# Pacing of the vector engine against the row gathers in the layer 2 edge stage

A Trainium2 kernel in raw Bass, reviewed for correctness before it was run.

## The reference

~~~python
import numpy as np
import jax
import jax.numpy as jnp
def _softmax(x, axis=-1):
    return jax.nn.softmax(x, axis=axis)
def _gelu(x):
    return jax.nn.gelu(x, approximate=True)
def _silu(x):
    return jax.nn.silu(x)
def _sigmoid(x):
    return jax.nn.sigmoid(x)
def _layernorm(x, axis=-1, eps=1e-05):
    m = jnp.mean(x, axis=axis, keepdims=True)
    v = jnp.var(x, axis=axis, keepdims=True)
    return (x - m) / jnp.sqrt(v + eps)
def _scatter_add(tgt, idx, src, axis=0):
    return tgt.at[idx].add(src)
def _segment_sum(src, seg, n):
    return jax.ops.segment_sum(src, seg, n)
kernel_name = 'mk_gnn_preln_d4_gnn_r32_2cb539'
def setup_inputs(seed: int=0):
    np.random.seed(seed)
    _w = jnp.asarray
    def _rec_inputs():
        import jax
        import jax.numpy as jnp
        _gk = jax.random.key(seed)
        x = -0.0003713 + 1 * jax.random.normal(jax.random.fold_in(_gk, 1), (3125, 128), jnp.float32)
        src = jax.random.randint(jax.random.fold_in(_gk, 2), (50000,), 0, 3125, jnp.int32)
        dst = jax.random.randint(jax.random.fold_in(_gk, 3), (50000,), 0, 3125, jnp.int32)
        _o = jnp.argsort(dst, stable=True)
        src = src[_o]
        dst = dst[_o]
        edge_weight = jax.random.uniform(jax.random.fold_in(_gk, 13), (50000,), jnp.float32, 0.0, 1)
        return (x, src, dst, edge_weight)
    x, src, dst, edge_weight = _rec_inputs()
    def _L0_gnn_setup():
        import jax, jax.numpy as jnp
        import numpy as np
        N_NODES = 3125
        N_EDGES = 50000
        DIM_IN = 128
        DIM_OUT = 128
        key = jax.random.key(seed)
        k1, k2, k3, k4, k5, k6 = jax.random.split(key, 6)
        stdv = 1.0 / np.sqrt(DIM_OUT)
        inputs = {'input': jax.random.normal(k1, (N_NODES, DIM_IN), dtype=jnp.float32), 'edge_src': jax.random.randint(k2, (N_EDGES,), 0, N_NODES, dtype=jnp.int32), 'edge_dst': jax.random.randint(k3, (N_EDGES,), 0, N_NODES, dtype=jnp.int32), 'edge_weight': jax.random.uniform(k4, (N_EDGES,), dtype=jnp.float32), 'weight': jax.random.uniform(k5, (DIM_IN, DIM_OUT), dtype=jnp.float32, minval=-stdv, maxval=stdv), 'bias': jax.random.uniform(k6, (DIM_OUT,), dtype=jnp.float32, minval=-stdv, maxval=stdv)}
        return inputs
    _L0_gnn_all = _L0_gnn_setup()
    _L0_gnn_in = {k: v for k, v in _L0_gnn_all.items() if k in ('weight', 'bias')}
    del _L0_gnn_all
    def _L1_gnn_setup():
        import jax, jax.numpy as jnp
        import numpy as np
        N = 3125
        E = 25000
        D = 128
        OUT = 128
        key = jax.random.key(seed)
        k = jax.random.split(key, 6)
        x = jax.random.normal(k[0], (N, D), dtype=jnp.float32)
        edge_index = jax.random.randint(k[1], (2, E), 0, N, dtype=jnp.int64)
        Wl = jax.random.normal(k[2], (D, OUT), dtype=jnp.float32) / np.sqrt(D)
        bl = jax.random.normal(k[3], (OUT,), dtype=jnp.float32) * 0.01
        Wr = jax.random.normal(k[4], (D, OUT), dtype=jnp.float32) / np.sqrt(D)
        br = jax.random.normal(k[5], (OUT,), dtype=jnp.float32) * 0.01
        return {'x': x, 'edge_index': edge_index, 'Wl': Wl, 'bl': bl, 'Wr': Wr, 'br': br}
    _L1_gnn_all = _L1_gnn_setup()
    _L1_gnn_in = {k: v for k, v in _L1_gnn_all.items() if k in ('Wl', 'bl', 'Wr', 'br')}
    del _L1_gnn_all
    def _L2_gnn_setup():
        import jax, jax.numpy as jnp
        import numpy as np
        N, E, D, H, LAYERS = (50000, 25000, 128, 8, 2)
        LRELU_ALPHA = 0.2
        def _seg_softmax(logits, seg, n):
            m = jax.ops.segment_max(logits, seg, num_segments=n)
            z = jnp.exp(logits - m[seg])
            s = jax.ops.segment_sum(z, seg, num_segments=n)
            return z / jnp.maximum(s[seg], 1e-16)
        def _gat_layer(x, src, dst, W, a_src, a_dst, concat):
            n = x.shape[0]
            outs = []
            for h in range(W.shape[0]):
                Wh = x @ W[h]
                es = Wh @ a_src[h]
                ed = Wh @ a_dst[h]
                e = jax.nn.leaky_relu(es[src] + ed[dst], LRELU_ALPHA)
                att = _seg_softmax(e, dst, n)
                out = jax.ops.segment_sum(att[:, None] * Wh[src], dst, num_segments=n)
                outs.append(out)
            if concat:
                return jax.nn.elu(jnp.concatenate(outs, axis=-1))
            return jnp.mean(jnp.stack(outs, axis=0), axis=0)
        def _rel_gcn_layer(x, src, dst, w, W):
            n = x.shape[0]
            deg = jax.ops.segment_sum(w, dst, num_segments=n)
            norm = w / jnp.maximum(deg[dst], 1e-16)
            h = x @ W
            agg = jax.ops.segment_sum(norm[:, None] * h[src], dst, num_segments=n)
            return jax.nn.relu(agg)
        key = jax.random.key(seed)
        ks = jax.random.split(key, 12)
        s = 1.0 / np.sqrt(D)
        return {'x': jax.random.normal(ks[0], (N, D), dtype=jnp.float32), 'edge_index': jax.random.randint(ks[1], (2, E), 0, N, dtype=jnp.int64), 'edge_weight': jax.random.uniform(ks[2], (E,), dtype=jnp.float32), 'gat_W0': jax.random.normal(ks[3], (H, D, D // H), dtype=jnp.float32) * s, 'gat_a0_src': jax.random.normal(ks[4], (H, D // H), dtype=jnp.float32) * s, 'gat_a0_dst': jax.random.normal(ks[5], (H, D // H), dtype=jnp.float32) * s, 'gat_W1': jax.random.normal(ks[6], (H, D, D), dtype=jnp.float32) * s, 'gat_a1_src': jax.random.normal(ks[7], (H, D), dtype=jnp.float32) * s, 'gat_a1_dst': jax.random.normal(ks[8], (H, D), dtype=jnp.float32) * s, 'gcn_W0': jax.random.normal(ks[9], (D, D), dtype=jnp.float32) * s, 'gcn_W1': jax.random.normal(ks[10], (D, D), dtype=jnp.float32) * s}
    _L2_gnn_all = _L2_gnn_setup()
    _L2_gnn_in = {k: v for k, v in _L2_gnn_all.items() if k in ('gat_W0', 'gat_a0_src', 'gat_a0_dst', 'gat_W1', 'gat_a1_src', 'gat_a1_dst', 'gcn_W0', 'gcn_W1')}
    del _L2_gnn_all
    def _L3_gnn_setup():
        import jax, jax.numpy as jnp
        import numpy as np
        STEP = 10
        def _diffusion(x, edge_index, t):
            N = x.shape[0]
            self_loop = jnp.arange(N, dtype=edge_index.dtype)
            row = jnp.concatenate([edge_index[0], self_loop])
            col = jnp.concatenate([edge_index[1], self_loop])
            deg = jax.ops.segment_sum(jnp.ones_like(col, x.dtype), col, num_segments=N)
            dinv = deg ** (-0.5)
            norm = dinv[row] * dinv[col]
            t_norm = jax.nn.softmax(t, axis=0)
            def step(h, _):
                h = jax.ops.segment_sum(norm[:, None] * h[row], col, num_segments=N)
                return (h, h)
            _, hs = jax.lax.scan(step, x, None, length=STEP - 1)
            return t_norm[0] * x + jnp.einsum('kf,knf->nf', t_norm[1:], hs)
        key = jax.random.key(seed)
        k1, k2, k3, k4, k5 = jax.random.split(key, 5)
        N, E, F_in, F_out, K = (50000, 18750, 128, 128, 1)
        x = jax.random.normal(k1, (N, F_in), dtype=jnp.float32)
        edge_index = jax.random.randint(k2, (2, E), 0, N, dtype=jnp.int64)
        t = jax.random.normal(k3, (STEP, F_in), dtype=jnp.float32) * 0.1
        glorot = lambda k, shape: jax.random.uniform(k, shape, jnp.float32, -1.0, 1.0) * jnp.sqrt(6.0 / (shape[-2] + shape[-1]))
        init_weight = glorot(k4, (K, F_in, F_out))
        root_weight = glorot(k5, (1, K, F_in, F_out))
        bias = jnp.zeros((1, K, 1, F_out), dtype=jnp.float32)
        return {'x': x, 'edge_index': edge_index, 't': t, 'init_weight': init_weight, 'root_weight': root_weight, 'bias': bias}
    _L3_gnn_all = _L3_gnn_setup()
    _L3_gnn_in = {k: v for k, v in _L3_gnn_all.items() if k in ('t', 'init_weight', 'root_weight', 'bias')}
    del _L3_gnn_all
    return {'x': x, 'src': src, 'dst': dst, 'edge_weight': edge_weight, 'L0_gnn_weight': _L0_gnn_in['weight'], 'L0_gnn_bias': _L0_gnn_in['bias'], 'L1_gnn_Wl': _L1_gnn_in['Wl'], 'L1_gnn_bl': _L1_gnn_in['bl'], 'L1_gnn_Wr': _L1_gnn_in['Wr'], 'L1_gnn_br': _L1_gnn_in['br'], 'L2_gnn_gat_W0': _L2_gnn_in['gat_W0'], 'L2_gnn_gat_a0_src': _L2_gnn_in['gat_a0_src'], 'L2_gnn_gat_a0_dst': _L2_gnn_in['gat_a0_dst'], 'L2_gnn_gat_W1': _L2_gnn_in['gat_W1'], 'L2_gnn_gat_a1_src': _L2_gnn_in['gat_a1_src'], 'L2_gnn_gat_a1_dst': _L2_gnn_in['gat_a1_dst'], 'L2_gnn_gcn_W0': _L2_gnn_in['gcn_W0'], 'L2_gnn_gcn_W1': _L2_gnn_in['gcn_W1'], 'L3_gnn_t': _L3_gnn_in['t'], 'L3_gnn_init_weight': _L3_gnn_in['init_weight'], 'L3_gnn_root_weight': _L3_gnn_in['root_weight'], 'L3_gnn_bias': _L3_gnn_in['bias']}
def reference(x, src, dst, edge_weight, L0_gnn_weight, L0_gnn_bias, L1_gnn_Wl, L1_gnn_bl, L1_gnn_Wr, L1_gnn_br, L2_gnn_gat_W0, L2_gnn_gat_a0_src, L2_gnn_gat_a0_dst, L2_gnn_gat_W1, L2_gnn_gat_a1_src, L2_gnn_gat_a1_dst, L2_gnn_gcn_W0, L2_gnn_gcn_W1, L3_gnn_t, L3_gnn_init_weight, L3_gnn_root_weight, L3_gnn_bias):
    import jax
    import jax.numpy as jnp
    def _L0_gnn_ref(input, edge_src, edge_dst, edge_weight, weight, bias):
        import jax, jax.numpy as jnp
        import numpy as np
        N_NODES = 3125
        N_EDGES = 50000
        DIM_IN = 128
        DIM_OUT = 128
        support = jnp.matmul(input, weight)
        gathered = support[edge_src] * edge_weight[:, None]
        output = jax.ops.segment_sum(gathered, edge_dst, num_segments=input.shape[0])
        return output + bias
    def _L1_gnn_ref(x, edge_index, Wl, bl, Wr, br):
        import jax, jax.numpy as jnp
        import numpy as np
        N = 3125
        E = 25000
        D = 128
        OUT = 128
        n = x.shape[0]
        tgt = edge_index[0]
        nbr = edge_index[1]
        agg_sum = jax.ops.segment_sum(x[nbr], tgt, num_segments=n)
        deg = jax.ops.segment_sum(jnp.ones((edge_index.shape[1],), x.dtype), tgt, num_segments=n)
        agg = agg_sum / jnp.maximum(deg, 1.0)[:, None]
        out = jax.nn.relu(x @ Wl + bl + agg @ Wr + br)
        norm = jnp.linalg.norm(out, axis=1, keepdims=True) + 1e-06
        return out / norm
    def _L2_gnn_ref(x, edge_index, edge_weight, gat_W0, gat_a0_src, gat_a0_dst, gat_W1, gat_a1_src, gat_a1_dst, gcn_W0, gcn_W1):
        import jax, jax.numpy as jnp
        import numpy as np
        N, E, D, H, LAYERS = (50000, 25000, 128, 8, 2)
        LRELU_ALPHA = 0.2
        def _seg_softmax(logits, seg, n):
            m = jax.ops.segment_max(logits, seg, num_segments=n)
            z = jnp.exp(logits - m[seg])
            s = jax.ops.segment_sum(z, seg, num_segments=n)
            return z / jnp.maximum(s[seg], 1e-16)
        def _gat_layer(x, src, dst, W, a_src, a_dst, concat):
            n = x.shape[0]
            outs = []
            for h in range(W.shape[0]):
                Wh = x @ W[h]
                es = Wh @ a_src[h]
                ed = Wh @ a_dst[h]
                e = jax.nn.leaky_relu(es[src] + ed[dst], LRELU_ALPHA)
                att = _seg_softmax(e, dst, n)
                out = jax.ops.segment_sum(att[:, None] * Wh[src], dst, num_segments=n)
                outs.append(out)
            if concat:
                return jax.nn.elu(jnp.concatenate(outs, axis=-1))
            return jnp.mean(jnp.stack(outs, axis=0), axis=0)
        def _rel_gcn_layer(x, src, dst, w, W):
            n = x.shape[0]
            deg = jax.ops.segment_sum(w, dst, num_segments=n)
            norm = w / jnp.maximum(deg[dst], 1e-16)
            h = x @ W
            agg = jax.ops.segment_sum(norm[:, None] * h[src], dst, num_segments=n)
            return jax.nn.relu(agg)
        src, dst = (edge_index[0], edge_index[1])
        gat_params = [(gat_W0, gat_a0_src, gat_a0_dst), (gat_W1, gat_a1_src, gat_a1_dst)]
        gcn_params = [gcn_W0, gcn_W1]
        x1, x2 = (x, x)
        for i in range(LAYERS):
            W, a_s, a_d = gat_params[i]
            x1 = _gat_layer(x1, src, dst, W, a_s, a_d, concat=i != LAYERS - 1)
            x2 = _rel_gcn_layer(x2, src, dst, edge_weight, gcn_params[i])
        return jnp.maximum(x1, x2)
    def _L3_gnn_ref(x, edge_index, t, init_weight, root_weight, bias):
        import jax, jax.numpy as jnp
        import numpy as np
        STEP = 10
        def _diffusion(x, edge_index, t):
            N = x.shape[0]
            self_loop = jnp.arange(N, dtype=edge_index.dtype)
            row = jnp.concatenate([edge_index[0], self_loop])
            col = jnp.concatenate([edge_index[1], self_loop])
            deg = jax.ops.segment_sum(jnp.ones_like(col, x.dtype), col, num_segments=N)
            dinv = deg ** (-0.5)
            norm = dinv[row] * dinv[col]
            t_norm = jax.nn.softmax(t, axis=0)
            def step(h, _):
                h = jax.ops.segment_sum(norm[:, None] * h[row], col, num_segments=N)
                return (h, h)
            _, hs = jax.lax.scan(step, x, None, length=STEP - 1)
            return t_norm[0] * x + jnp.einsum('kf,knf->nf', t_norm[1:], hs)
        y = _diffusion(x, edge_index, t)
        out = jnp.einsum('nf,kfg->kng', y, init_weight)
        out = out + jnp.einsum('nf,kfg->kng', y, root_weight[0])
        out = out + bias[0]
        out = jax.nn.relu(out)
        return out.mean(axis=0)
    edge_index = jnp.stack([src, dst])
    h = jnp.maximum(_layernorm(x, axis=-1), 0.0)
    x = x + _L0_gnn_ref(h, src, dst, edge_weight, L0_gnn_weight, L0_gnn_bias)
    h = jnp.maximum(_layernorm(x, axis=-1), 0.0)
    x = x + _L1_gnn_ref(h, edge_index, L1_gnn_Wl, L1_gnn_bl, L1_gnn_Wr, L1_gnn_br)
    h = jnp.maximum(_layernorm(x, axis=-1), 0.0)
    x = x + _L2_gnn_ref(h, edge_index, edge_weight, L2_gnn_gat_W0, L2_gnn_gat_a0_src, L2_gnn_gat_a0_dst, L2_gnn_gat_W1, L2_gnn_gat_a1_src, L2_gnn_gat_a1_dst, L2_gnn_gcn_W0, L2_gnn_gcn_W1)
    h = jnp.maximum(_layernorm(x, axis=-1), 0.0)
    x = x + _L3_gnn_ref(h, edge_index, L3_gnn_t, L3_gnn_init_weight, L3_gnn_root_weight, L3_gnn_bias)
    return x
_drawn_inputs = setup_inputs
def setup_inputs(seed=0):
    import zlib
    import numpy as np
    out = dict(_drawn_inputs(seed))
    spreads = {'L3_gnn_bias': (0.0, 0.317)}
    factors = {'L0_gnn_bias': 2.738,
     'L1_gnn_bl': 200.0,
     'L1_gnn_br': 200.0,
     'L2_gnn_gat_a0_src': 198.825,
     'L2_gnn_gat_a0_dst': 200.0,
     'L2_gnn_gat_a1_src': 200.0,
     'L2_gnn_gat_a1_dst': 200.0,
     'L3_gnn_t': 43.495,
     'L1_gnn_Wr': 2.679,
     'L1_gnn_Wl': 4.204}
    for name, (base, spread) in spreads.items():
        noise = np.random.default_rng([zlib.crc32(name.encode()), seed]).standard_normal(out[name].shape)
        drawn = base * np.exp(spread * noise) if base else spread * noise
        out[name] = jnp.asarray(drawn.astype(out[name].dtype))
    for name, factor in factors.items():
        out[name] = (out[name] * factor).astype(out[name].dtype)
    return out
~~~

## The kernel before

This version passed the check below.

Parts that the change does not touch are left out, as marked.

~~~python
from contextlib import ExitStack
import concourse.bass as bass
from concourse import mybir
F32, BF16 = mybir.dt.float32, mybir.dt.bfloat16
F32R = mybir.dt.float32r
I32, U32, I16 = mybir.dt.int32, mybir.dt.uint32, mybir.dt.int16
ALU = mybir.AluOpType
ACT = mybir.ActivationFunctionType
AX_X = mybir.AxisListType.X
AX_XY = mybir.AxisListType.XY
P = 128
D = 128
N = 3125
NB = -(-N // P)
NP = NB * P
E = 50000
NC = 392
WIN = 16
H = 8
BC = 8
NBATCH = NC // BC
BIG = 1e30
STEPS = 10
GUARD = 5000
WORDS = 53200
CW = NB * NP // 2
SMALL, LARGE = 2.0 ** -110, 2.0 ** 110
# ... lines 28 to 88 left out
def build(nc, a, out):
    ctx = ExitStack()
    with ctx:
        sem = lambda name: ctx.enter_context(nc.semaphore(name))
        arena_at = -(-nc.sbuf_base // 32) * 32
        arena = ctx.enter_context(nc.sbuf_tensor("arena", [P, WORDS], F32))
        banks = ctx.enter_context(nc.psum_tensor("banks", [P, 8, 512], F32))
# ... lines 96 to 112 left out
        def dram(name, shape, dt=F32):
            return nc.dram_tensor(name, shape, dt).ap()
# ... lines 115 to 138 left out
        SRC = keep.get([NC], I32)
        REL = keep.get([NC])
        WT = keep.get([NC])
        FI = keep.get([NC], I32)
        SHARED = keep.get([NC])
        FLAG = keep.get([1], I32)
        keep_end = keep.word
        C = at(0, [NB, NP], BF16)
        CF = at(0, [CW])
        ACC0 = at(keep_end, [NP])
        AGG = at(keep_end, [NP])
        odeg = at(keep_end + NP + NB * 3 * D // 2, [NB])
        ACC = at(0, [H + 1, NP])
        ACC2 = at(0, [2, NP])
        SACC = at(keep_end, [NP], parts=3 * (H + 1))
# ... lines 154 to 174 left out
        NG = len(groups())
# ... lines 176 to 188 left out
        T = NC // P + 1
# ... lines 190 to 232 left out
        def setup():
# ... lines 234 to 239 left out
            FB = s0.get([NC])
# ... lines 241 to 409 left out
        CUTS = [0, 5, 10, 15, 20, NB]
        PIECES_SAVED = 16 * (len(CUTS) - 1)
        ADJ = PIECES_SAVED + 16
        loops_made, l1_counted = sem("loops_made"), sem("l1_counted")
        loops_at = 51200
        NLOW = 12
        QUAD = 4
# ... lines 417 to 425 left out
        TURN = 27
        NCOUNTED = NB - 2
# ... lines 428 to 441 left out
        NODES = [Node(b) for b in range(NB)]
        FIRST_LATE = next(b for b in range(NB) if NODES[b].slot + 32 > NC)
        QUARTERS = [(b, q) for b in range(FIRST_LATE) for q in range(NLOW // QUAD)]
        def layer0_edges(early):
            s2 = Space(at, L0_at)
            R, RX, RBANK = L0_RING, 4, 4
            W1 = WIN + 1
            CC = NB * W1
            CS = W1 + CC
            G = s2.get([R, D])
            BY_HI_D = s2.get([RX, CC + 3], BF16)
            BY_LO = s2.get([RX, P], BF16)
            SH = s2.get([4, NB + 1])
            S = s2.get([2, BC, W1])
            columns = s2.get([CC + 1], I16)
            LO, KEY = s2.get([NC]), s2.get([NC])
            STEP = s2.get([NC], I32)
# ... lines 459 to 462 left out
            LOI, HII, HI = temp.get([NC], I32), temp.get([NC], I32), temp.get([NC])
            CT = [at(CT_at + k * QUAD * P // 2, [QUAD * P], BF16) for k in range(2)]
            windows_in = lambda c: banks[:, c % RBANK, 0:CS].rearrange("p (b w) -> p b w", w=W1)
            OUT = banks[:, 7, 0:D]
# ... lines 467 to 474 left out
            LAST = max(NC + 3, max(n.slot for n in NODES) + 17)
# ... lines 476 to 765 left out
        def layer1_sums(begin, early):
            early.weights = node_weights.use(early.landed)
            AHEAD = 6
            ONE = NB - 1
# ... lines 770 to 778 left out
            CT = [at(CT_at, [QUAD * P], BF16), at(CT_at + QUAD * P // 2, [QUAD * P], BF16), at(CT3_at, [QUAD * P], BF16)]
# ... lines 780 to 880 left out
        def layer1_nodes(begin):
            X = at(keep_end + NP, [NB, D])
# ... lines 883 to 983 left out
        def layer1_tables(begin, early):
            ROW = 2 * D + 2 * H
            GR = groups()
# ... lines 987 to 1191 left out
        def scores(i, turn, Hn, V, ES, space, begin):
            K = D // H if i == 0 else D
# ... lines 1194 to 1246 left out
        def layer2_tables0(begin):
            H2 = at(keep_end, [NB, D])
            space = Space(at, keep_end + NP)
            V, ES = space.get([2 * H]), space.get([NB, 2 * H])
# ... lines 1251 to 1261 left out
        e2_dst = [sem(f"e2_dst{k}") for k in range(2)]
        e2_zero, e2_onehot, e2_dstf, e2_turned, e2_ot = sem("e2_zero"), sem("e2_onehot"), sem("e2_dstf"), sem("e2_turned"), sem("e2_ot")
        e2_differ, e2_flags, e2_bd, e2_edm = sem("e2_differ"), sem("e2_flags"), sem("e2_bd"), sem("e2_edm")
        e2_sum, e2_z, e2_zt, e2_ztc, e2_fw, e2_bw = sem("e2_sum"), sem("e2_z"), sem("e2_zt"), sem("e2_ztc"), sem("e2_fw"), sem("e2_bw")
        e2_ex, e2_m1, e2_m2, e2_less, e2_exp, e2_back, e2_a = (sem(f"e2_{k}") for k in ("ex", "m1", "m2", "less", "exp", "back", "a"))
        e2_spread, e2_mm, e2_kept, e2_shared, e2_acc, e2_sacc = (sem(f"e2_{k}") for k in ("spread", "mm", "kept", "shared", "acc", "sacc"))
        e2_windows = sem("e2_windows")
        of_windows = [sem(f"e2_windows{k}") for k in range(3)]
        e2_hi, e2_rest, e2_mid, e2_split = (sem(f"e2_{k}") for k in ("hi", "rest", "mid", "split"))
        SLOTS, AFTER, LEAD, PER = 10, 11, 2, 3
        def layer2_edges(i, begin, nodes):
            table, row = value_table if i == 0 else gat1_table, 2 * D + H
            acc, GROUPS = (ACC2, 2) if i == 0 else (ACC, H + 1)
            space = Space(at, node_at)
            RB = 5
            RING = RB * BC
            G = at(ring_at, [RING, row])
            R4, R3, RS, RE, RO = 4, 3, 7, 3, 5
            OH = [space.get([BC, WIN + 1], BF16) for _ in range(RO)]
            OHW = [space.get([BC * WIN], BF16) for _ in range(2)]
            OT = [space.get([P]) for _ in range(2)]
            EDR = [space.get([H]) for _ in range(RE)]
            BD = [space.get([BC, H]) for _ in range(2)]
            DLI = [space.get([P + 2], I32, 64) for _ in range(2)]
            DLF = [space.get([P + 2], parts=64) for _ in range(2)]
            EQ = [space.get([P + 1], parts=64) for _ in range(2)]
            MF, MN = ([space.get([P], parts=64) for _ in range(R3)] for _ in range(2))
            Z = [space.get([64]) for _ in range(2)]
            ZT = [space.get([P], parts=64) for _ in range(R3)]
            FW = space.get([P], parts=64)
            ML = [space.get([P], parts=64) for _ in range(R4)]
            MM = space.get([P], parts=64)
            DF = [space.get([P], parts=64) for _ in range(2)]
            A = [space.get([BC, H + 1]) for _ in range(R3)]
            if i:
                S = [space.get([H + 1, WIN + 1]) for _ in range(RS)]
            else:
                OHF, OHV = ([space.get([BC, WIN + 1]) for _ in range(R3)] for _ in range(2))
            AP = [space.get([BC, 3, H + 1], BF16) for _ in range(R3)]
            RST = space.get([BC, H + 1])
            SH = [space.get([GROUPS]) for _ in range(2)]
            SHW = [space.get([1], parts=3 * (H + 1)) for _ in range(2)]
            assert space.word <= end_weights_at
            HS = PER * WIN + 1
            PS = GROUPS * HS
            NGR = -(-NC // PER)
            last_of = lambda g: min(PER * g + PER, NC) - 1
            NBK = 4 if i else 5
            bank_of = lambda c: (4, 5, 6, 1, 7)[c // PER % NBK]
            sums_in = lambda c: banks[:, bank_of(c), 0:PS].rearrange("p (h w) -> p h w", w=HS)[:, :, c % PER * WIN:c % PER * WIN + WIN + 1]
            weights_in = lambda c: banks[0:3 * (H + 1), bank_of(c), PS + c % PER * WIN:PS + c % PER * WIN + WIN + 1]
            nb0, nc0, ng0, sh0 = i * NBATCH, i * NC, i * NGR, i * (NGR - 1)
            before = lambda ring, k: len(range(k, NBATCH, ring)) if i else 0
            of_rows = gathered[0:RB]
            rows0 = [16 * len(range(k, NC, L0_RING)) + 16 * BC * before(RB, k) for k in range(RB)]
            windows0 = [16 * BC * before(RE, k) for k in range(RE)]
            chunk_at = {SLOTS * (b + 2) + AFTER + j * SLOTS // BC: b * BC + j for b in range(NBATCH) for j in range(BC)}
            sums_at = {s + LEAD: c for s, c in chunk_at.items()}
            def pool(e):
                begin(e)
                e.wait_ge(adj_saved, ADJ)
                for b in range(NBATCH):
                    for c in range(BC * b, BC * b + BC):
                        if c >= RING:
                            e.wait_ge(e2_mm, nc0 + c - RING + 1)
                        gather(e, G[:, c % RING, :], table, SRC[:, c:c + 1]).then_inc(of_rows[b % RB], 16)
            def g_landed(e, b):
                e.wait_ge(of_rows[b % RB], rows0[b % RB] + 16 * BC * (b // RB + 1))
            def sp(e):
                begin(e)
                first = Windows(e, FI, f"e2w_{i}")
                for b in range(NBATCH):
                    if i and b == RE:
                        nodes.begin_sp(e)
                    if i:
                        for g in nodes.sp_at(b):
                            nodes.x_store(e, g)
                            nodes.x_load(e, g + 1)
                    if b >= RE:
                        e.wait_ge(e2_bd, nb0 + b - RE + 1)
                    first.load(b * BC)
                    for j in range(BC):
                        e.dma_start(EDR[b % RE][j * WIN:(j + 1) * WIN, :], first.rows(ed_table[i], b * BC + j)).then_inc(of_windows[b % RE], 16)
                    ap = bass.AP(tensor=dst_flat.tensor, offset=b * BC * P, ap=[[P, BC], [0, H], [1, P + 2]])
                    if b >= 2:
                        e.wait_ge(e2_dstf, nb0 + b - 1)
                    e.dma_start(DLI[b % 2], ap).then_inc(e2_dst[b % 2], 16)
                first.free()
                if i:
                    for b in range(NBATCH, NBATCH + 8):
                        for g in nodes.sp_at(b):
                            nodes.x_store(e, g)
                            nodes.x_load(e, g + 1)
            def dve(e):
                begin(e)
                e.wait_ge(adj_saved, ADJ)
                e.memset(acc[:, :, N + 1:NP], 0.0)
                e.memset(SACC[:, N + 1:NP], 0.0).then_inc(e2_zero, 1)
                def one_hot(b):
                    c0 = b * BC
                    if b >= RO:
                        e.wait_ge(e2_mm, nc0 + c0 + BC - RO * BC)
                    e.tensor_copy(OH[b % RO][:, :, WIN], SHARED[:, c0:c0 + BC])
                    e.tensor_tensor(OH[b % RO][:, :, 0:WIN], iota_w.unsqueeze(1).broadcast_to([P, BC, WIN]),
                                    REL[:, c0:c0 + BC].unsqueeze(2).broadcast_to([P, BC, WIN]), ALU.is_equal).then_inc(e2_onehot, 1)
                    e.wait_ge(e2_dst[b % 2], 16 * (before(2, b % 2) + b // 2 + 1))
                    if b >= 2:
                        e.wait_ge(e2_flags, nb0 + b - 1)
                    e.tensor_copy(DLF[b % 2], DLI[b % 2]).then_inc(e2_dstf, 1)
                def flags(b):
                    k3, k2 = b % R3, b % 2
                    d = DLF[k2]
                    e.wait_ge(e2_dstf, nb0 + b + 1)
                    if b >= 2:
                        e.wait_ge(e2_bw, nb0 + b - 1)
                    if b >= R3:
                        e.wait_ge(e2_m2, nb0 + b - R3 + 1)
                    e.tensor_tensor(EQ[k2], d[:, 0:P + 1], d[:, 1:P + 2], ALU.not_equal).then_inc(e2_differ, 1)
                    e.tensor_scalar(MF[k3], d[:, 1:P + 1], d[:, 0:1], -BIG, ALU.not_equal, ALU.mult)
                    e.tensor_scalar(MN[k3], d[:, 1:P + 1], d[:, P + 1:P + 2], -BIG, ALU.not_equal, ALU.mult)
                    e.wait_ge(e2_differ, nb0 + b + 1)
                    e.tensor_scalar(EQ[k2], EQ[k2], -BIG, None, ALU.mult).then_inc(e2_flags, 1)
                def expand(b):
                    e.wait_ge(of_windows[b % RE], windows0[b % RE] + 16 * BC * (b // RE + 1))
                    if b >= 2:
                        e.wait_ge(e2_edm, nb0 + b - 1)
                    e.tensor_tensor(BD[b % 2], EDR[b % RE].unsqueeze(1).broadcast_to([P, BC, H]),
                                    slot_mask.unsqueeze(2).broadcast_to([P, BC, H]), ALU.mult).then_inc(e2_bd, 1)
                def logits(b):
                    k2, s = b % 2, (b * BC) % RING
                    z = Z[k2].rearrange("p (c h) -> p c h", h=H)
                    e.wait_ge(e2_edm, nb0 + b + 1)
                    g_landed(e, b)
                    if b >= 2:
                        e.wait_ge(e2_zt, nb0 + b - 1)
                    e.tensor_tensor(z, banks[:, 0, P:P + BC * H].rearrange("p (c h) -> p c h", h=H), G[:, s:s + BC, D:D + H], ALU.add).then_inc(e2_sum, 1)
                    e.wait_ge(e2_sum, nb0 + b + 1)
                    e.scalar_tensor_tensor(Z[k2], Z[k2], 0.2, Z[k2], ALU.mult, ALU.max).then_inc(e2_z, 1)
                def scans(b):
                    k4, k3, k2 = b % R4, b % R3, b % 2
                    e.wait_ge(e2_ztc, nb0 + b + 1)
                    e.wait_ge(e2_flags, nb0 + b + 1)
                    if b:
                        e.wait_ge(e2_bw, nb0 + b)
                    e.tensor_tensor_scan(FW, EQ[k2][:, 0:P], ZT[k3], -BIG, ALU.add, ALU.max).then_inc(e2_fw, 1)
                    e.wait_ge(e2_fw, nb0 + b + 1)
                    if b >= R4 - 1:
                        e.wait_ge(e2_ex, nb0 + b - R4 + 2)
                    if b >= R4:
                        e.wait_ge(e2_m2, nb0 + b - R4 + 1)
                    e.tensor_tensor_scan(ML[k4][:, ::-1], EQ[k2][:, P:0:-1], FW[:, ::-1], -BIG, ALU.add, ALU.max).then_inc(e2_bw, 1)
                def maxima(b):
                    k4, k3, k2 = b % R4, b % R3, b % 2
                    o = banks[0:64, 3, 0:2]
                    c0 = b * BC
                    if b >= R3:
                        e.wait_ge(e2_mm, nc0 + c0 + BC - R3 * BC)
                    e.tensor_copy(A[k3][:, :, H], WT[:, c0:c0 + BC])
                    e.wait_ge(e2_ex, nb0 + b + 1)
                    if b:
                        e.wait_ge(e2_less, nb0 + b)
                    e.scalar_tensor_tensor(MM, MF[k3], o[:, 0:1], ML[k4], ALU.add, ALU.max).then_inc(e2_m1, 1)
                    e.wait_ge(e2_m1, nb0 + b + 1)
                    e.scalar_tensor_tensor(MM, MN[k3], o[:, 1:2], MM, ALU.add, ALU.max).then_inc(e2_m2, 1)
                    e.wait_ge(e2_m2, nb0 + b + 1)
                    if b >= 2:
                        e.wait_ge(e2_back, nb0 + b - 1)
                    e.tensor_tensor(DF[k2], ZT[k3], MM, ALU.subtract).then_inc(e2_less, 1)
                def spread(c):
                    b, j = divmod(c, BC)
                    k4, k3 = b % R4, b % R3
                    e.wait_ge(e2_a, nb0 + b + 1)
                    e.wait_ge(e2_less, nb0 + b + 1)
                    e.wait_ge(e2_onehot, nb0 + b + 1)
                    if i == 0:
                        if j == 0:
                            e.tensor_tensor(OHV[k3], OH[b % RO], A[k3][:, :, H:H + 1].broadcast_to([P, BC, WIN + 1]), ALU.mult)
                        rows = G[:, c % RING, 0:D].rearrange("p (h k) -> p h k", h=H)
                        e.tensor_tensor(rows, rows, A[k3][:, j, 0:H].unsqueeze(2).broadcast_to([P, H, D // H]), ALU.mult).then_inc(e2_spread, 1)
                        return
                    if c >= RS:
                        e.wait_ge(e2_mm, nc0 + c - RS + 1)
                    e.tensor_tensor(S[c % RS], OH[b % RO][:, j, :].unsqueeze(1).broadcast_to([P, H + 1, WIN + 1]),
                                    A[k3][:, j, :].unsqueeze(2).broadcast_to([P, H + 1, WIN + 1]), ALU.mult).then_inc(e2_spread, 1)
                def split(b):
                    k3 = b % R3
                    hi, mid, lo = (AP[k3][:, :, k, :] for k in range(3))
                    e.wait_ge(e2_hi, nb0 + b + 1)
                    if b:
                        e.wait_ge(e2_split, nb0 + b)
                    e.tensor_tensor(RST, A[k3], hi, ALU.subtract).then_inc(e2_rest, 1)
                    e.wait_ge(e2_rest, nb0 + b + 1)
                    e.tensor_copy(mid, RST).then_inc(e2_mid, 1)
                    e.wait_ge(e2_mid, nb0 + b + 1)
                    e.tensor_tensor(lo, RST, mid, ALU.subtract).then_inc(e2_split, 1)
                def share(g):
                    c = PER * g
                    pv, wv = sums_in(c)[:, :, 0], weights_in(c)[:, 0:1]
                    e.wait_ge(e2_kept, ng0 + g + 1)
                    e.tensor_tensor(pv, pv, SH[(g - 1) % 2], ALU.add)
                    e.tensor_tensor(wv, wv, SHW[(g - 1) % 2], ALU.add).then_inc(e2_shared, 1)
                if i:
                    nodes.begin_dve(e)
                for p in range(NBATCH + 4):
                    if i and p == 4:
                        nodes.degrees(e)
                    if i and p == 5:
                        nodes.halves(e)
                    for q in range(SLOTS):
                        c = chunk_at.get(SLOTS * p + q)
                        if c is not None:
                            spread(c)
                            if c % PER == 1 and c > 3 * PER:
                                share(c // PER - 2)
                        if q == 0 and p < NBATCH:
                            one_hot(p)
                        if q == 1 and 1 <= p <= NBATCH:
                            scans(p - 1)
                        if q == 2 and 3 <= p < NBATCH + 3:
                            split(p - 3)
                        if q == 2 and p < NBATCH:
                            expand(p)
                        if q == 5 and 2 <= p < NBATCH + 2:
                            maxima(p - 2)
                        if q == 6 and p < NBATCH:
                            logits(p)
                        if i:
                            nodes.dve_at(e, p, q)
                        if q == 8 and p < NBATCH:
                            flags(p)
                share(NGR - 2)
                share(NGR - 1)
            def pe(e):
                begin(e)
                if i:
                    e.wait_ge(t_made, 1)
                spare = wide.bitcast(BF16)[:, 0:512]
                def busy(*columns):
                    if i:
                        for n in columns:
                            e.matmul(banks[:, 7, 0:n], identb, spare[:, 0:n], start=True, stop=True, skip_group_check=True)
                busy(*[512] * 24)
                def turn(b):
                    e.wait_ge(e2_windows, nb0 + b + 1)
                    if b:
                        e.wait_ge(e2_ot, nb0 + b)
                        e.wait_ge(e2_sum, nb0 + b)
                    e.transpose(banks[:, 0, :].bitcast(BF16)[:, 0:P], OHW[b % 2], identb).then_inc(e2_turned, 1)
                def look_up(b):
                    e.wait_ge(e2_ot, nb0 + b + 1)
                    e.wait_ge(e2_bd, nb0 + b + 1)
                    if b:
                        e.wait_ge(e2_sum, nb0 + b)
                    e.matmul(banks[:, 0, P:P + BC * H], OT[b % 2], BD[b % 2].rearrange("p j h -> p (j h)"), start=True, stop=True).then_inc(e2_edm, 1)
                def turn_logits(b):
                    e.wait_ge(e2_z, nb0 + b + 1)
                    if b:
                        e.wait_ge(e2_ztc, nb0 + b)
                    e.transpose(banks[0:64, 2, 0:P], Z[b % 2], ident).then_inc(e2_zt, 1)
                def exchange(b):
                    me = ML[b % R4]
                    pr = ML[(b - 1) % R4] if b else None
                    ne = ML[(b + 1) % R4] if b < NBATCH - 1 else None
                    o = banks[0:64, 3, 0:2]
                    e.wait_ge(e2_bw, nb0 + min(b + 2, NBATCH))
                    if b:
                        e.wait_ge(e2_m2, nb0 + b)
                    e.matmul(o[:, 0:1], wide[0:64, P - H:P - H + 64], me[:, P - 1:P], start=True, stop=pr is None)
                    if pr is not None:
                        e.matmul(o[:, 0:1], wide[0:64, P + 64 - H:P + 128 - H], pr[:, P - 1:P], start=False, stop=True)
                    x = e.matmul(o[:, 1:2], wide[0:64, P + H:P + H + 64], me[:, 0:1], start=True, stop=ne is None)
                    if ne is not None:
                        x = e.matmul(o[:, 1:2], wide[0:64, P - 64 + H:P + H], ne[:, 0:1], start=False, stop=True)
                    x.then_inc(e2_ex, 1)
                def turn_back(b):
                    e.wait_ge(e2_exp, nb0 + b + 1)
                    if b:
                        e.wait_ge(e2_a, nb0 + b)
                    e.transpose(banks[:, 3, P:P + 64], DF[b % 2], ident[0:64, 0:64]).then_inc(e2_back, 1)
                def sums(c):
                    b, j = divmod(c, BC)
                    k4, k3, g = b % R4, b % R3, c // PER
                    begins = c % PER == 0
                    pv = sums_in(c)
                    rows = G[:, c % RING, :]
                    e.wait_ge(e2_spread, nc0 + c + 1)
                    g_landed(e, b)
                    if begins and g >= NBK:
                        e.wait_ge(e2_sacc, nc0 + PER * (g - NBK + 1))
                    if i == 0:
                        e.wait_ge(e2_hi, b + 1)
                        e.matmul(pv[:, 0, :], rows[:, 0:D], OHF[k3][:, j, :], start=begins, stop=True, skip_group_check=True)
                        e.matmul(pv[:, 1, :], rows[:, D + H:], OHV[k3][:, j, :], start=False, stop=True, skip_group_check=True)
                    else:
                        e.matmul(pv[:, 0:H, :], rows[:, 0:D], S[c % RS][:, 0:H, :], start=begins, stop=True, skip_group_check=True)
                        e.matmul(pv[:, H, :], rows[:, D + H:], S[c % RS][:, H, :], start=False, stop=True, skip_group_check=True)
                    e.wait_ge(e2_split, nb0 + b + 1)
                    e.matmul(weights_in(c), AP[k3][:, j, :, :].rearrange("p k h -> p (k h)"), OH[b % RO][:, j, :],
                             start=False, stop=True, skip_group_check=True).then_inc(e2_mm, 1)
                for p in range(NBATCH + 4):
                    for q in range(SLOTS):
                        c = sums_at.get(SLOTS * p + q)
                        if SLOTS * p + q < 4 * SLOTS + AFTER + LEAD:
                            busy(512, 512, 512)
                        if c is not None:
                            sums(c)
                            busy(512, *(() if i and p >= min(nodes.begins) else (256,)))
                        if i:
                            nodes.pe_at(e, p, q)
                        if q == 1 and p < NBATCH:
                            turn(p)
                        if q == 3 and 2 <= p < NBATCH + 2:
                            exchange(p - 2)
                        if q == 4 and p < NBATCH:
                            look_up(p)
                        if q == 8 and 2 <= p < NBATCH + 2:
                            turn_back(p - 2)
                        if q == 8 and p < NBATCH:
                            turn_logits(p)
            def act(e):
                begin(e)
                e.wait_ge(adj_saved, ADJ)
                first = Windows(e, FI, f"e2_{i}")
                if i:
                    nodes.begin_act(e)
                def windows_alone(b):
                    e.wait_ge(e2_onehot, nb0 + b + 1)
                    if b >= 2:
                        e.wait_ge(e2_turned, nb0 + b - 1)
                    e.activation(OHW[b % 2].rearrange("p (c w) -> p c w", w=WIN), OH[b % RO][:, :, 0:WIN], ACT.Copy).then_inc(e2_windows, 1)
                def turned(b):
                    e.wait_ge(e2_turned, nb0 + b + 1)
                    if b >= 2:
                        e.wait_ge(e2_edm, nb0 + b - 1)
                    e.activation(OT[b % 2], banks[:, 0, :].bitcast(BF16)[:, 0:P], ACT.Copy).then_inc(e2_ot, 1)
                def logits_turned(b):
                    e.wait_ge(e2_zt, nb0 + b + 1)
                    if b >= R3:
                        e.wait_ge(e2_less, nb0 + b - R3 + 1)
                    e.activation(ZT[b % R3], banks[0:64, 2, 0:P], ACT.Copy).then_inc(e2_ztc, 1)
                def expo(b):
                    e.wait_ge(e2_less, nb0 + b + 1)
                    e.activation(DF[b % 2], DF[b % 2], ACT.Exp).then_inc(e2_exp, 1)
                def turned_back(b):
                    e.wait_ge(e2_back, nb0 + b + 1)
                    if b >= R3:
                        e.wait_ge(e2_mm, nc0 + b * BC + BC - R3 * BC)
                    e.activation(A[b % R3][:, :, 0:H], banks[:, 3, P:P + 64].rearrange("p (c h) -> p c h", h=H), ACT.Copy).then_inc(e2_a, 1)
                def high_part(b):
                    k3 = b % R3
                    e.wait_ge(e2_a, nb0 + b + 1)
                    e.wait_ge(e2_less, nb0 + b + 1)
                    if i == 0:
                        e.activation(OHF[k3], OH[b % RO], ACT.Copy)
                    e.activation(AP[k3][:, :, 0, :], A[k3], ACT.Copy).then_inc(e2_hi, 1)
                def keep_shared(g):
                    c = last_of(g)
                    e.wait_ge(e2_mm, nc0 + c + 1)
                    if g >= 2:
                        e.wait_ge(e2_shared, sh0 + g - 1)
                    e.activation(SH[g % 2], sums_in(c)[:, :, WIN], ACT.Copy)
                    e.activation(SHW[g % 2], weights_in(c)[:, WIN:WIN + 1], ACT.Copy).then_inc(e2_kept, 1)
                def store(c):
                    if c % BC == 0:
                        first.load(c)
                    if c % PER == 0 and c:
                        e.wait_ge(e2_shared, sh0 + c // PER)
                    if c:
                        e.wait_ge(e2_acc, nc0 + c)
                    else:
                        e.wait_ge(e2_zero, i + 1)
                    e.activation(first.of(acc, c), sums_in(c)[:, :, 0:WIN], ACT.Copy).then_inc(e2_acc, 1)
                    if c:
                        e.wait_ge(e2_sacc, nc0 + c)
                    e.activation(first.of(SACC, c), weights_in(c)[:, 0:WIN], ACT.Copy).then_inc(e2_sacc, 1)
                for p in range(NBATCH + 4):
                    for q in range(SLOTS):
                        c = sums_at.get(SLOTS * p + q)
                        if c is not None:
                            if c % PER == 0 and c:
                                keep_shared(c // PER - 1)
                            if c >= 7:
                                store(c - 7)
                        if q == 0 and p < NBATCH:
                            windows_alone(p)
                        if q == 2 and p < NBATCH:
                            turned(p)
                        if i:
                            nodes.act_at(e, p, q)
                        if q == 6 and 2 <= p < NBATCH + 2:
                            expo(p - 2)
                        if q == 9 and p < NBATCH:
                            logits_turned(p)
                        if q == 9 and 2 <= p < NBATCH + 2:
                            turned_back(p - 2)
                            high_part(p - 2)
                whole = PER * (NGR - 1)
                for c in range(NC - 7, whole):
                    store(c)
                keep_shared(NGR - 1)
                for c in range(whole, NC):
                    store(c)
                first.free()
            return Stage(sp=sp, act=act, pool=pool, dve=dve, pe=pe)
        def l2_edges0_done(e):
# ... lines 1667 to 1680 left out
        def layer2_nodes0(begin, rows, turn=0):
            K = D // H
            space = Space(at, node_at)
            SV = space.get([NB, H + 1])
            Wg, Wc = space.get([H, K]), space.get([D])
            EX = space.get([NB, D])
            V = at(node_at, [2 * H])
            ES = at(node_at + 2 * H, [NB, 2 * H])
# ... lines 1689 to 1754 left out
        def layer2_mid(begin):
            space = Space(at, 2 * NP, ring_at)
            W = space.get([H, D])
            AV, PR = space.get([2, H * D]), space.get([2, H * D])
            V, ES, SV = space.get([2 * H]), space.get([NB, 2 * H]), space.get([NB, H + 1])
            EX = [space.get([4, D]) for _ in range(2)]
            HT = [space.get([4 * D]) for _ in range(2)]
            K = D // H
# ... lines 1763 to 1894 left out
        def layer2_nodes1(begin, rows):
            space = Space(at, node_at)
            SV = space.get([NB, H + 1])
            Wg, Wc = space.get([H, D]), space.get([D])
            PR = [space.get([H, D]) for _ in range(2)]
# ... lines 1900 to 1957 left out
        HALFW = 448
        RANGES = [(0, 2 * HALFW), (2 * HALFW, 2 * HALFW), (4 * HALFW, 2 * HALFW), (6 * HALFW, HALFW)]
        TILES = 8
# ... lines 1961 to 1963 left out
        UW = (NB - 1) * 2 * D + D
# ... lines 1965 to 1967 left out
        TB = at(tb_at, [STEPS, D])
# ... lines 1969 to 1974 left out
        Y = at(tables_at, [NB, D])
# ... lines 1976 to 2009 left out
        LAST, HALF = NB - 1, P // 2
# ... lines 2011 to 2022 left out
        PIECES = [tuple(range(0, 14, 2)), tuple(range(18, 24)), tuple(range(1, 18, 2)), (24,), (14, 16)]
        SOURCES = PIECES[0] + PIECES[1][:2] + PIECES[2] + PIECES[1][2:] + PIECES[3] + PIECES[4]
        RETURNED = {sb: j for j, piece in enumerate(PIECES) for sb in piece}
        class EndNodes:
            EARLY = NB - 2
            SPANS = [(b, 4) for b in range(0, 20, 4)] + [(20, NB - 20)]
            NS = len(SPANS)
            LOW = slice(0, 4)
            def __init__(self):
# ... lines 2032 to 2037 left out
                NS = self.NS
# ... lines 2039 to 2110 left out
            def weigh(self, e, b):
                SV = self.SV[b % 2]
# ... lines 2113 to 2236 left out
        def layer2_end(ends):
            LATE = (NB - 2, NB - 1)
            G_LATE = ends.NS - 1
# ... lines 2240 to 2279 left out
        LAG = 6
        END = NB - LAG
# ... lines 2282 to 2290 left out
        def diffusion(begin, ends):
            VISITS = visits()
            PIECE = [(s, sb, r) for s, sb, ranges in VISITS for r in ranges]
            FULL = 4 * NB
            FIRST = [sum(len(v[2]) for v in VISITS[:i]) for i in range(len(VISITS))]
            COUNT = len(PIECE)
            AHEAD = 5
# ... lines 2298 to 2303 left out
            PAIRS = [(b, min(2, NB - b)) for b in range(0, NB, 2)]
            pair_at = {4 * (j + 4) + 3: j for j in range(len(PAIRS))}
            TURNS = [(0, 0, 4, 0), (0, 4, 3, 1), (1, 7, 4, 2), (1, 11, 3, 3), (2, 14, 4, 4), (2, 18, 3, 7), (3, 21, 4, 6)]
            NT = len(TURNS)
# ... lines 2308 to 2312 left out
            GROUPS = [(0, 0, 4, 7), (0, 4, 3, 0), (1, 7, 4, 1), (1, 11, 3, 2), (2, 14, 4, 3), (2, 18, 3, 4), (3, 21, 4, 5)]
            group_at = {FULL * last + place: g for g, place in enumerate((*places[0:4], range_end[2] + 2, range_end[2] + 4))}
            NGS = len(GROUPS)
# ... lines 2316 to 2320 left out
            TX = [space.get([D]) for _ in range(3)]
            DG = [space.get([P]) for _ in range(4)]
            HS = [space.get([2 * P]) for _ in range(3)]
            W = [at(turned_at + k * 2 * HALFW, [2 * HALFW]) for k in range(2)]
            space = Space(at, U_at, U_at + END * 2 * D)
            XR = space.get([NB, D])
            XO = [space.get([4, D]) for _ in range(2)]
            space = Space(at, tn_at + STEPS + 2)
            Wi, Bi = space.get([D]), space.get([D])
            DEAD = FULL * last + 4 * -(-NB // 2)
# ... lines 2331 to 2607 left out
        def output(begin):
# ... lines 2609 to 2611 left out
            YT = [at(tables_at + NB * 3 * D // 2 + k * 4 * D, [4 * D]) for k in range(2)]
            XO = [at(tables_at + NB * 3 * D // 2 + (2 + k) * 4 * D, [4, D]) for k in range(2)]
# ... lines 2614 to 2676 left out
        KI, GI, DI = (low.get([1], I32) for _ in range(3))
        WV, KF, DUMP, CNT, MARK = (low.get([1]) for _ in range(5))
        EQA, TRI, PRA = (low.get([P]) for _ in range(3))
        GR = low.get([2 * D + H])
        EDG, ZG, MG = (low.get([H]) for _ in range(3))
        COLS = (H + 1) * D + H + 1
        VA, CUR = low.get([COLS]), low.get([COLS])
# ... lines 2684 to 2689 left out
        HX, UA, DG = any_space.get([NB, D]), any_space.get([NB, D]), any_space.get([NB])
# ... lines 2691 to 3075 left out
def kernel(**inputs):
# ... lines 3077 to 3082 left out
    for name in inputs:
        v = _np.ascontiguousarray(inputs[name])
        arrays[f"in_{name}"] = v
        args[name] = nc.dram_tensor(f"in_{name}", v.shape, _mybir.dt.from_np(v.dtype), kind="ExternalInput").ap()
    out = nc.dram_tensor("out", [N, D], F32, kind="ExternalOutput").ap()
# ... lines 3088 to 3091 left out
~~~

## The change

In the layer 2 edge stage, Pool gathers one 128-row chunk at a time, eight chunks per batch, while the vector engine walks ten slots per batch. The change adds `with_gathers(p, q)`, called at the top of every slot, so that the vector engine advances in step with the gathers. It waits for a growing share of the next needed batch, from one chunk at slot 8 of the previous turn to seven at slot 5, just ahead of the full wait in `logits`. No data path, buffer or arithmetic changes.

~~~diff
--- before.py
+++ after.py
@@ -1453,8 +1453,13 @@
                     e.wait_ge(e2_rest, nb0 + b + 1)
                     e.tensor_copy(mid, RST).then_inc(e2_mid, 1)
                     e.wait_ge(e2_mid, nb0 + b + 1)
                     e.tensor_tensor(lo, RST, mid, ALU.subtract).then_inc(e2_split, 1)
+                def with_gathers(p, q):
+                    b, n = (p, q + 4) if q < 6 else (p + 1, q - 6)
+                    n = n * BC // SLOTS
+                    if b < NBATCH and n:
+                        e.wait_ge(of_rows[b % RB], rows0[b % RB] + 16 * BC * (b // RB) + 16 * n)
                 def share(g):
                     c = PER * g
                     pv, wv = sums_in(c)[:, :, 0], weights_in(c)[:, 0:1]
                     e.wait_ge(e2_kept, ng0 + g + 1)
@@ -1467,8 +1472,9 @@
                         nodes.degrees(e)
                     if i and p == 5:
                         nodes.halves(e)
                     for q in range(SLOTS):
+                        with_gathers(p, q)
                         c = chunk_at.get(SLOTS * p + q)
                         if c is not None:
                             spread(c)
                             if c % PER == 1 and c > 3 * PER:
~~~

## The check

The check is the build for the chip, then a run in the instruction-level simulator with its race detector on. The run must end, and the outputs must be finite and agree with the reference within bounds. The ways it can end:

A. it passes
B. a data race: two accesses to the same memory (SBUF, PSUM or DRAM) that nothing orders, a PSUM bank conflict among them
C. a semaphore race: a wait that different increments can meet, or an increment or clear that is not ordered with a wait and can change what the wait sees
D. deadlock or hang: instructions wait on each other for ever, whether the build finds the cycle, the simulator stops, or the run times out
E. NaN or inf turns up in an output or on the way
F. wrong values: finite, but they differ from the reference by more than the check allows
G. a read of memory that was never written or still holds another tile's data, or an access out of bounds
H. the build refuses the kernel: no space, an operand or instruction that the hardware rules do not allow, or a check of the builder such as low-precision accumulation
I. the chip stops the program with an error

## The review, before the run

The diff adds only waits on the vector queue. It cannot remove an ordering, change a value or move an access. The risks are a cycle, a wrong count, and the legitimacy of the wait itself.

**Counts.** For `q < 6` the batch is `p` and `n = (q+4)*8//10`, which gives 3, 4, 4, 5, 6, 7. For `q >= 6` the batch is `p+1` and `n` is 0, 0, 1, 2. The zeros are skipped by `if b < NBATCH and n`. At p = 48 with q >= 6, b = 49 is skipped, and so are the drain turns. The base `rows0[b % RB] + 16 * BC * (b // RB)` is the one in `g_landed`, including layer 0's increments and, for i = 1, those of the first pass. The target is at most base + 112, below the 128 that the batch delivers. Every target is reachable.

**Deadlock.** Gather c waits for `e2_mm >= nc0 + c - RING + 1` with RING = 40, so batch b chunk j needs `sums` of batch b-5 chunk j.
- PE runs that at slot 10(b-3)+11+(10j//8)+2. The new vector wait for the same chunk is about 14 slots later.
- The matching `spread` and `split` were issued on the vector queue before the wait.
- First case: slot (4, 8) wants chunk 40, which needs `sums(0)` at PE slot 33. That needs `spread(0)` at slot 31 and `split(0)` at slot 32, both earlier than slot 48.
- `one_hot(b)` already waits for all sums of batch b-5 at (b, 0), so the dependence is not new in kind.
- The ACT path through `e2_sacc` and `e2_shared` also trails earlier vector slots.
- At p = 0 the gathers need only `begin` and `adj_saved`.

No cycle found.

**Buffers and PSUM.** G, OH, A, S, ML and the banks keep their old waits, and `logits` and `sums` still call `g_landed` for the whole batch. The partial wait guards no read. Data races, uninitialised reads, numerics and space are as in the version that passed.

**The semaphore wait.** This is the place that deserves the least trust. Pool issues the eight gathers of batch b back to back, each with `.then_inc(of_rows[b % RB], 16)`, and all eight share one semaphore.
- In the first five batches nothing holds Pool between gathers. Later, `e2_mm` can release several at once, and no gather waits for an earlier gather of its batch to land.
- At (0, 0) the vector engine waits for base + 48 while up to eight DMAs can add to that semaphore.
- The Trainium skill's page "DMA: Bandwidth & Descriptors" says each of the 16 engines posts its own +1, that DMAs on one queue are not ordered in completion, and that an intermediate value does not say which bytes landed.
- So base + 48 can be met by chunks 0, 1 and 2, by other chunks, or by parts of many. That is a wait that different increments can meet.

The old code avoids this everywhere it can be seen. `g_landed` waits for all 128 increments of a batch. The next batch on that semaphore is b+5, whose first gather follows `sums(8b)`, which itself waited for the full batch. `of_windows` and `e2_dst` are rings of semaphores waited at full counts, and layer 0 counts `gathered` per ring slot.

The new wait has no such property: for n of 1 to 7 the remaining 8-n gathers are not ordered after it. Nothing reads memory on its strength, so results would be right. A detector that judges semaphores on their own should still object, already at the first slot of the first pass. It could pass only if the detector treats gathers of one Pool queue as completing in order, or ignores waits that guard no access.

Chances: A 25%, B 2%, C 68%, D 3%, E 0.5%, F 0.5%, G 0.5%, H 0.3%, I 0.2%.

Forecast: C.

## The result

The version failed with a semaphore race.

~~~text
SemaphoreRace: DVE (I-40398) waits for semaphore $130 gathered0 >= 688, which can be met by Pool (I-33077) (incremented it to 656), Pool (I-33080) (incremented it to 672), Pool (I-33083) (incremented it to 688) and also by Pool (I-33092) (incremented it to 736), Pool (I-33095) (incremented it to 752), Pool (I-33098) (incremented it to 768): on hardware the wait may pass after either.
~~~

## The repair

A later version passed the same check. Against the failing version:

~~~diff
--- before.py
+++ after.py
@@ -1306,33 +1306,37 @@
             PS = GROUPS * HS
             NGR = -(-NC // PER)
             last_of = lambda g: min(PER * g + PER, NC) - 1
             NBK = 4 if i else 5
             bank_of = lambda c: (4, 5, 6, 1, 7)[c // PER % NBK]
             sums_in = lambda c: banks[:, bank_of(c), 0:PS].rearrange("p (h w) -> p h w", w=HS)[:, :, c % PER * WIN:c % PER * WIN + WIN + 1]
             weights_in = lambda c: banks[0:3 * (H + 1), bank_of(c), PS + c % PER * WIN:PS + c % PER * WIN + WIN + 1]
             nb0, nc0, ng0, sh0 = i * NBATCH, i * NC, i * NGR, i * (NGR - 1)
             before = lambda ring, k: len(range(k, NBATCH, ring)) if i else 0
-            of_rows = gathered[0:RB]
-            rows0 = [16 * len(range(k, NC, L0_RING)) + 16 * BC * before(RB, k) for k in range(RB)]
+            THIRDS = (3, 3, 2)
+            third_of = lambda b, t: gathered[b % RB * 3 + t]
+            rows0 = [[16 * len(range(3 * k + t, NC, L0_RING)) * (3 * k + t < L0_RING) + 16 * THIRDS[t] * before(RB, k) for t in range(3)] for k in range(RB)]
             windows0 = [16 * BC * before(RE, k) for k in range(RE)]
             chunk_at = {SLOTS * (b + 2) + AFTER + j * SLOTS // BC: b * BC + j for b in range(NBATCH) for j in range(BC)}
             sums_at = {s + LEAD: c for s, c in chunk_at.items()}
             def pool(e):
                 begin(e)
                 e.wait_ge(adj_saved, ADJ)
                 for b in range(NBATCH):
                     for c in range(BC * b, BC * b + BC):
                         if c >= RING:
                             e.wait_ge(e2_mm, nc0 + c - RING + 1)
-                        gather(e, G[:, c % RING, :], table, SRC[:, c:c + 1]).then_inc(of_rows[b % RB], 16)
+                        gather(e, G[:, c % RING, :], table, SRC[:, c:c + 1]).then_inc(third_of(b, c % BC // 3), 16)
+            def third_landed(e, b, t):
+                e.wait_ge(third_of(b, t), rows0[b % RB][t] + 16 * THIRDS[t] * (b // RB + 1))
             def g_landed(e, b):
-                e.wait_ge(of_rows[b % RB], rows0[b % RB] + 16 * BC * (b // RB + 1))
+                for t in range(3):
+                    third_landed(e, b, t)
             def sp(e):
                 begin(e)
                 first = Windows(e, FI, f"e2w_{i}")
                 for b in range(NBATCH):
                     if i and b == RE:
                         nodes.begin_sp(e)
                     if i:
                         for g in nodes.sp_at(b):
                             nodes.x_store(e, g)
@@ -1449,22 +1453,20 @@
                     e.wait_ge(e2_hi, nb0 + b + 1)
                     if b:
                         e.wait_ge(e2_split, nb0 + b)
                     e.tensor_tensor(RST, A[k3], hi, ALU.subtract).then_inc(e2_rest, 1)
                     e.wait_ge(e2_rest, nb0 + b + 1)
                     e.tensor_copy(mid, RST).then_inc(e2_mid, 1)
                     e.wait_ge(e2_mid, nb0 + b + 1)
                     e.tensor_tensor(lo, RST, mid, ALU.subtract).then_inc(e2_split, 1)
                 def with_gathers(p, q):
-                    b, n = (p, q + 4) if q < 6 else (p + 1, q - 6)
-                    n = n * BC // SLOTS
-                    if b < NBATCH and n:
-                        e.wait_ge(of_rows[b % RB], rows0[b % RB] + 16 * BC * (b // RB) + 16 * n)
+                    if p < NBATCH and q in (0, 3):
+                        third_landed(e, p, q // 3)
                 def share(g):
                     c = PER * g
                     pv, wv = sums_in(c)[:, :, 0], weights_in(c)[:, 0:1]
                     e.wait_ge(e2_kept, ng0 + g + 1)
                     e.tensor_tensor(pv, pv, SH[(g - 1) % 2], ALU.add)
                     e.tensor_tensor(wv, wv, SHW[(g - 1) % 2], ALU.add).then_inc(e2_shared, 1)
                 if i:
                     nodes.begin_dve(e)
                 for p in range(NBATCH + 4):
@@ -1545,19 +1547,18 @@
                         e.wait_ge(e2_a, nb0 + b)
                     e.transpose(banks[:, 3, P:P + 64], DF[b % 2], ident[0:64, 0:64]).then_inc(e2_back, 1)
                 def sums(c):
                     b, j = divmod(c, BC)
                     k4, k3, g = b % R4, b % R3, c // PER
                     begins = c % PER == 0
                     pv = sums_in(c)
                     rows = G[:, c % RING, :]
                     e.wait_ge(e2_spread, nc0 + c + 1)
-                    g_landed(e, b)
                     if begins and g >= NBK:
                         e.wait_ge(e2_sacc, nc0 + PER * (g - NBK + 1))
                     if i == 0:
                         e.wait_ge(e2_hi, b + 1)
                         e.matmul(pv[:, 0, :], rows[:, 0:D], OHF[k3][:, j, :], start=begins, stop=True, skip_group_check=True)
                         e.matmul(pv[:, 1, :], rows[:, D + H:], OHV[k3][:, j, :], start=False, stop=True, skip_group_check=True)
                     else:
                         e.matmul(pv[:, 0:H, :], rows[:, 0:D], S[c % RS][:, 0:H, :], start=begins, stop=True, skip_group_check=True)
                         e.matmul(pv[:, H, :], rows[:, D + H:], S[c % RS][:, H, :], start=False, stop=True, skip_group_check=True)
~~~

## Which parts matter

Each of these was run through the same check:

- only the part of the repair at lines 1554 to 1554 (from `g_landed(e, b)`) of the failing version: failed with a semaphore race, as before
- the repair without its part at lines 1554 to 1554 (from `g_landed(e, b)`) of the failing version: passed the check

## Why

**The fault.** In `pool`, the eight gathers of a batch all increment one semaphore: `gather(...).then_inc(of_rows[b % RB], 16)`. The added `with_gathers` waits on it for part of the batch: `rows0[b % RB] + 16 * BC * (b // RB) + 16 * n`, with n from 1 to 7. No gather of the batch waits for an earlier one to land. A count of 16n therefore does not identify the first n gathers.

**The message.** The wait is `gathered0 >= 688`.
- In the second pass `rows0[0]` includes 16·8·10 = 1280, so 688 belongs to the first pass.
- At turn 0, slot 0, n = (0+4)·8//10 = 3, and 688 − 48 = 640 = 16·40.
- Forty layer 0 increments on this semaphore fit `len(range(0, NC, L0_RING))` with a ring of 10. `L0_RING` is left out above. The repair's guard `(3 * k + t < L0_RING)` has an effect only below 15, which agrees.
- Eight gathers then run from 656 to 768 in steps of 16. The tool names 656, 672 and 688 as meeting the wait, and 736, 752 and 768 as meeting it too.
- The Pool instruction numbers fit: steps of three, and a gap of nine where 704 and 720 are not listed.
- For these chunks `if c >= RING` is false, so Pool does not pause between the eight.

The report is thus the first trip of the changed loop. Three landings are needed, and three of the later gathers can supply them as well as the first three.

**What the repair does.**
- `THIRDS`, `third_of` and the new `.then_inc(third_of(b, c % BC // 3), 16)` spread a batch over three semaphores, with 3, 3 and 2 gathers.
- `third_landed` waits for all increments of its third: `16 * THIRDS[t] * (b // RB + 1)` over the base.
- `with_gathers` now makes only such waits, for third 0 at slot 0 and third 1 at slot 3.
- Within a pass, the next gathers on the same semaphore are those of batch b+5. They wait on `e2_mm` for a `sums` of batch b, which follows a `spread` of batch b. That `spread` comes after `logits(b)` and its `g_landed` in the vector queue. Within a pass, then, no later increment can stand in for a missing one; between the passes the order rests on `begin`, which is left out above.
- `rows0` must follow. It adds the layer 0 increments only for indices that layer 0 used, and counts first-pass batches by the size of the third.
- `g_landed` now waits for all three thirds, so readers still get the whole batch.

This is a cure: passing now means that a named set of gathers has landed. The pacing is kept in coarser steps.

**What has nothing to do with it.** Removing `g_landed(e, b)` from `sums` is independent. Alone it left the semaphore race, and the repair without it passed. The wait was redundant there, because `e2_spread` already follows the vector engine's `g_landed`.

**Not settled.** Deleting `with_gathers` would restore the version that passed. No run shows the three-way split without a change to `with_gathers`, or the reverse. The report names one wait. That the other values of n and the later batches race too follows from the same code, but was not run. Why the message omits 704 and 720 is not shown.

## On a chip

Wrong data would not be expected. The wait could pass on a different set of landings, since the Trainium skill's page "DMA: Bandwidth & Descriptors" says that an intermediate semaphore value does not tell which bytes have landed, but no read depends on it, because `logits` and `sums` still wait for the whole batch through `g_landed`. Only the pacing would be inexact; this rests on that page and the code, with no chip run shown.

## The review in hindsight

The forecast was right, and so was the place. The deciding step was to ask what the semaphore's value means, apart from whether any read relies on the wait: "for n of 1 to 7 the remaining 8-n gathers are not ordered after it". That step used two lines of code: the shared `.then_inc(of_rows[b % RB], 16)`, and the `e2_mm` wait that does not apply before c reaches RING.

The review also named the first occurrence, "base + 48" at (0, 0). The tool's 688 fits this as 640 + 48.

Its contrast with `g_landed`, where the full count of 128 is reached before batch b+5 can add to the semaphore, is the property that the repair restores per third. It also noted that `sums` follows the full wait, and it closed the deadlock suspicion with slot numbers.

The 25% left for a pass rested on a detector that takes one queue's gathers as completing in order, or that ignores waits guarding no access. The run showed that neither holds here. No step that the forecast rested on was wrong.

## What to carry to other kernels

When a change adds a wait for part of what several DMAs in flight add to one semaphore, ask which increments can make up that count. If later DMAs, ordered neither after the counted ones nor after the wait, can be in flight too, the wait is a semaphore race even when no read depends on it. Give each group that must be waited for separately its own semaphore, wait for its full count, and check that the group's next use is ordered after that wait. Recount the starting values when semaphores are carried over from an earlier stage.
